# A change to a kernel

A Trainium2 kernel in raw Bass for eight cores. Each change is traced through the code before it is run; then its result is given, and at the end why.

## The inputs

From the reference program:

~~~python
kernel_name = 'mk_sandwich_d1_jaxref_1024_8fa582'
~~~

The reference program's inputs, by name, type and shape, before any split over the cores:

~~~text
L0_attn_x: float32 [8, 4096, 1024]
L0_ffn_slot_init: float32 [64, 1024]
L0_ffn_w1: float32 [2048, 512]
L0_ffn_b1: float32 [512]
L0_ffn_w2: float32 [512, 64]
L0_ffn_b2: float32 [64]
L0_ffn_tau: float32 [1]
L0_ffn_Wih: float32 [3072, 1024]
L0_ffn_Whh: float32 [3072, 1024]
L0_ffn_bih: float32 [3072]
L0_ffn_bhh: float32 [3072]
L0_ffn_wq: float32 [1024, 256]
L0_ffn_bq: float32 [256]
L0_ffn_wk: float32 [1024, 256]
L0_ffn_bk: float32 [256]
L0_ffn_wv: float32 [1024, 1024]
L0_ffn_bv: float32 [1024]
L0_ffn_ln_g: float32 [1024]
L0_ffn_ln_b: float32 [1024]
L0_ffn_wvp: float32 [1024, 1024]
L0_ffn_bvp: float32 [1024]
L0_ffn_wo: float32 [1024, 1024]
L0_ffn_bo: float32 [1024]
~~~

## The kernel

This version passes the check below. Parts that the changes do not touch are left out, as marked.

~~~python
import numpy as np
import ml_dtypes
import concourse.bass as bass
import concourse.mybir as mybir
from concourse.bass_utils import run_bass_kernel_spmd
from contextlib import ExitStack
F32 = mybir.dt.float32
BF16 = mybir.dt.bfloat16
AF = mybir.ActivationFunctionType
OP = mybir.AluOpType
AX = mybir.AxisListType.X
P = 128
NT = 32
NP = NT // 2
D = 1024
H = 512
NS = 64
DQ = 256
EPS = 1e-5
ROOT_EPS = EPS ** 0.5
NCORES = 8
NX1 = 5
NPAIRED = 12
NX3 = 8
GC = 4
NW = 3
NSP = 4
NMID = 3
NCHUNK = 52
NG = NCHUNK // GC
ROWS = ("bhr", "bhz", "bhn", "bir", "biz", "bin", "bv", "bvp", "g", "b", "bo")
NROW = 2 * len(ROWS)
SELECT = {"r": ("bhr", "bir"), "z": ("bhz", "biz"), "hn": ("bhn",), "in": ("bin",), "bv": ("bv",),
          "bvp": ("bvp",), "g": ("g",), "b": ("b",), "bo0": 0, "bo1": 1}
NSEL = len(SELECT)
def _build():
    nc = bass.Bass("TRN2", target_bir_lowering=False, dynamic_dma_scratch_size=4096)
    def din(name, shp, dt=F32):
        return nc.dram_tensor(name, shp, dt, kind="ExternalInput").ap()
    x_d = din("x", [NT * P, D])
    out_d = nc.dram_tensor("out", [NT * P, D], F32, kind="ExternalOutput").ap()
    w1a_d = din("w1a", [GC, P, D])
    w1b_d = din("w1b", [GC, P, D])
    w2_d = din("w2", [P, 4 * NS])
    b1_d = din("b1", [H])
    b2_d = din("b2", [NS])
    tau_d = din("tau", [1])
    st_d = din("slotT", [P, 8 * NS])
    spk_d = din("slotP", [P, H])
    whh_d = din("whh", [3, 2, GC, P, D])
    wmid_d = din("wmid", [NG, GC, P, D])
    x2_d = nc.dram_tensor("x2", [2 * NSP * P, D], F32, kind="Internal").ap()
    rows_d = din("rows", [NROW, H])
    bqk_d = din("bqk", [P, 4])
    cmat_d = din("c_mat", [P, 4 * P], BF16)
    ce2_d = din("c_e2", [P, NT])
    cps_d = din("c_ps", [P, P])
    csel_d = din("c_sel", [NS, NSEL * P], BF16)
    x_r = x_d.rearrange("(j p) c -> p j c", p=P)
    out_r = out_d.rearrange("(j p) c -> p j c", p=P)
    x2_r = x2_d.rearrange("(j p) c -> p j c", p=P)
    def row(ap, n, parts):
        return ap.rearrange("(o j) -> o j", o=1).broadcast_to((parts, n))
    es = ExitStack()
    with es:
        sbt = lambda name, shp, dt=F32: es.enter_context(nc.sbuf_tensor(name, shp, dt))
        sem = lambda name: es.enter_context(nc.semaphore(name))
# ... lines 68 to 81 left out
        r3 = vr
        half = sbt("half", [P, 4])
        nb = sbt("nb", [P, NT])
        tmp = sbt("tmp", [P, 8])
        smT = sbt("smT", [P, 8], BF16)
        smf = sbt("smf", [P, 8])
        crow = sbt("crow", [P, H], BF16)
        brow = sbt("brow", [NS, H], BF16)
        csel = sbt("csel", [NS, NSEL * P], BF16)
        tau = sbt("tau_s", [P, 1])
        itau = sbt("itau", [P, 1])
        dnr = mv[:, 0:1]
        bn6 = sbt("bn6", [P, 24])
        bqk = sbt("bqk_s", [P, 4])
        wsl = sbt("wsl", [P, NW * GC * D], BF16)
        x1b = sbt("x1b", [P, NX1 * D], BF16)
        tri, upr, one, eye = (cmat[:, k * P:(k + 1) * P] for k in range(4))
        R0 = es.enter_context(nc.psum_tensor("R0", [P, D], F32))
        R1 = es.enter_context(nc.psum_tensor("R1", [P, D], F32))
        R2 = es.enter_context(nc.psum_tensor("R2", [P, D], F32))
        R3 = es.enter_context(nc.psum_tensor("R3", [P, D], F32))
        RR = [R0, R1, R2, R3]
        SI = R2[:, 0:H]
        XB = R2[:, H:D].bitcast(BF16)
        BA = R3[:, 0:H]
        BB = R3[:, H:D]
        SPARE = R0[:, H:D]
        DN = R1[:, 0:1]
        ea = ExitStack()
        sba = lambda name, shp, dt=F32: ea.enter_context(nc.sbuf_tensor(name, shp, dt))
# ... lines 112 to 117 left out
        eb = db
# ... lines 119 to 128 left out
        sbm = lambda name, shp, dt=F32: em.enter_context(nc.sbuf_tensor(name, shp, dt))
        msl = sbm("msl", [P, NMID * GC * D], BF16)
        spk = x1b[:, 4 * D:5 * D].bitcast(F32)
        c_ps = sbm("cps", [P, P])
        aT = sbm("aT", [P, NP * P], BF16)
        siT = sbm("siT", [P, H], BF16)
        svd = sbm("svd", [P, D], BF16)
        snb = svd[:, 0:H]
        snT = svd[:, H:D]
        vb = siT
        svT = x1b[:, 4 * D:5 * D]
        svf = wsl[:, 8 * D:10 * D].bitcast(F32)
# ... lines 141 to 144 left out
        sm = sbm("smx", [P, 16])
        st3 = sbm("st3", [P, 4])
        em.close()
        pr = gh[:, 0:H]
        pz = gh[:, H:D]
        hn = gh[:, D:D + H]
        yv = pr
        def xs(j):
            return sb_x[:, j * D:(j + 1) * D]
        def x1s(j):
            return x1b[:, (j % NX1) * D:(j % NX1 + 1) * D]
        def x3s(j):
            return x3b[:, (j % NX3) * D:(j % NX3 + 1) * D]
        def pair(p):
            return sb_x[:, 2 * p * D:2 * (p + 1) * D]
        def slot(g):
            if NW <= g < NW + NSP:
                return pair(g - NW).bitcast(BF16)
            ten, k = ((wsl, g) if g < NW else (x1b, 0) if g == 7 else (msl, g - 8) if g < 11 else (wsl, g - 11))
            return ten[:, k * GC * D:(k + 1) * GC * D]
        def wch(c):
            return slot(c // GC)[:, (c % GC) * D:(c % GC + 1) * D]
        xTv = xT[:].rearrange("p (u c t k) -> p u c t k", u=2, t=2, k=P)
        s_xin = {a: sem(f"xin{a}") for a in (0, 1, *range(2, NT, 2))}
        s_wm = [sem(f"wm{g}") for g in range(NG)]
# ... lines 170 to 173 left out
        (s_st, s_w1a, s_w1b, s_w2, s_cmat, s_e2, s_tau, s_b1, s_b2, s_sel, s_bqk, s_spk, s_ps, s_out) = (
            sem(f"d_{n}") for n in ("st", "w1a", "w1b", "w2", "cmat", "e2", "tau", "b1", "b2", "sel", "bqk",
                                    "spk", "ps", "out"))
        s_set, s_r1, s_s2, s_r3, s_x3 = (sem(n) for n in ("set", "r1", "s2", "r3", "x3"))
        s_x1 = [sem("x1even"), sem("x1odd")]
        s_bn, s_agg, s_var, s_x2, s_xT = (sem(n) for n in ("bn", "agg", "var", "x2", "xT"))
        s_log, s_top, s_low, s_dist, s_wgt, s_al = (sem(n) for n in ("log", "top", "low", "dist", "wgt", "al"))
        s_smT, s_bhi, s_brow, s_itau, s_csum, s_crow = (
            sem(n) for n in ("smT", "bhi", "brow", "itau", "csum", "crow"))
        s_cum, s_tr, s_hA, s_hB, s_lg, s_si, s_gate, s_c0 = (
            sem(n) for n in ("cum", "tr", "hA", "hB", "lg", "si", "gate", "c0"))
        s_sqc, s_sqx, s_gA, s_gB, s_exp, s_gh = (
            sem(n) for n in ("sqc", "sqx", "gA", "gB", "exp", "gh"))
        (s_dn, s_siT0, s_pr, s_pz, s_pn, s_alT, s_snT0, s_qk, s_sc, s_pv, s_ebT0, s_sco, s_gb, s_psm, s_yT0, s_pvp, s_svT0,
         s_po) = (sem("m_" + n) for n in ("dn", "siT0", "pr", "pz", "pn", "alT", "snT0", "qk", "sc", "pv", "ebT0", "sco",
                                          "gb", "psm", "yT0", "pvp", "svT0", "po"))
        (s_siT, s_ebd0, s_gates, s_snT, s_qk1, s_soft, s_norm, s_yT, s_svT, s_mean, s_svd0) = (
            sem("m_" + n) for n in ("siT", "ebd0", "gates", "snT", "qk1", "soft", "norm", "yT", "svT", "mean", "svd0"))
        (s_tr_r, s_tr_z, s_tr_n, s_aT, s_eb, s_vb, s_svb, s_svT1, s_svf, s_svd1, s_yrs) = (
            sem("m_" + n) for n in ("tanh_r", "tanh_z", "tanh_n", "aT", "eb", "vb", "svb", "svT1", "svf", "svd1",
                                    "yrs"))
        s_tp, s_tq, s_tv, s_ts, s_tf = (sem("t_" + n) for n in ("prod", "sqr", "var", "scale", "sum"))
        def group(j):
            return j // 2 if j < NPAIRED else NPAIRED // 2 + (j - NPAIRED) // 4
        def group_size(j):
            return (2 if j % 2 else 0) if j < NPAIRED else (4 if j % 4 == 3 else 0)
        def xin(j):
            return s_xin[j if j < 2 else j - j % 2]
        FIRST, LAST = -4, NP + 6
        SPILL_AT = {4: 0, 5: 1, 6: 2, 7: 3}
        LOAD_AT = {8: (2,), 10: (0, 1), 11: (3,), 12: (4,), 13: (5,), 14: (6,)}
        GATE_AT = {5: 0, 7: 1, 9: 2}
        turns = list(range(2 * NSP, NT)) + list(range(2 * NSP))
        def by4(ap):
            return ap.rearrange("p (t s) -> p t s", s=NS)
        def sp_program(s):
            def load_x(a, n):
                s.dma_start(out=sb_x[:, a * D:(a + n) * D].rearrange("p (j c) -> p j c", c=D),
                            in_=x_r[:, a:a + n, :]).then_inc(s_xin[a], 16)
# ... lines 213 to 222 left out
            for i in range(FIRST, LAST):
                if i == NP:
                    s.dma_start(out=bqk[:], in_=bqk_d).then_inc(s_bqk, 16)
                    s.wait_ge(s_cum, NT)
                    s.dma_start(out=spk, in_=spk_d).then_inc(s_spk, 16)
# ... lines 228 to 239 left out
            s.wait_ge(s_sqx, NT)
            s.dma_start(out=c_ps[:], in_=cps_d).then_inc(s_ps, 16)
            for p in range(NSP):
                s.wait_ge(s_spill[p], 16)
                if p == 0:
                    s.wait_ge(s_pz, 2)
                elif p < 3:
                    s.wait_ge(s_pn, p)
                else:
                    s.wait_ge(s_qk, 1)
                s.wait_ge(s_wm[12], 16)
                s.dma_start(out=pair(p).rearrange("p (j c) -> p j c", c=D),
                            in_=x2_r[:, 2 * p:2 * p + 2, :]).then_inc(s_back[p], 16)
# ... lines 253 to 256 left out
        def pool_program(g):
            def load(name_sem, out, in_):
                g.dma_start(out=out, in_=in_).then_inc(name_sem, 16)
            def load_group(name_sem, out, in_):
                load(name_sem, out.rearrange("p (k c) -> p k c", c=D), in_.rearrange("k p c -> p k c"))
            def load_whh(n):
                for u in range(2):
                    load_group(s_whh[n][u], whh_at[n][:, u * GC * D:(u + 1) * GC * D], whh_d[n, u])
            def stats_pow(j):
                n = group_size(j)
                if n:
                    a = j - n + 1
                    g.wait_ge(s_var, group(j) + 1)
                    g.tensor_tensor(r1[:, a:j + 1], r1[:, a:j + 1], half[:, 0:n], op=OP.pow).then_inc(s_r1, 1)
            def make_x1(j):
                if not 0 <= j < NT:
                    return
                if j % (2 if j < NPAIRED else 4) == 0:
                    g.wait_ge(s_r1, group(j) + 1)
                if j >= NX1:
                    g.wait_ge(s_cum, j - NX1 + 3)
                g.tensor_scalar(x1s(j), xs(j), nm[:, j:j + 1], r1[:, j:j + 1],
                                op0=OP.add, op1=OP.mult).then_inc(s_x1[j % 2], 1)
            def scale2(j):
                if not 0 <= j < NT:
                    return
                g.wait_ge(s_sqc, j + 1)
                g.tensor_tensor(s2[:, j:j + 1], s2[:, j:j + 1], half[:, 0:1], op=OP.pow).then_inc(s_s2, 1)
            def make_x3(j):
# ... lines 286 to 296 left out
                g.tensor_scalar(x3s(j), xs(j), nm[:, j:j + 1], r3[:, j:j + 1],
                                op0=OP.add, op1=OP.mult).then_inc(s_x3, 1)
            load(s_st, sT[:], st_d)
            g.memset(rowf, 0.0).then_inc(s_set, 1)
# ... lines 301 to 309 left out
            for i in range(FIRST, LAST):
# ... lines 311 to 333 left out
                if i > 4 and 2 * i + 7 < NT:
                    stats_pow(2 * i + 7)
                if i <= 4 and 2 * i + 4 >= 0:
                    stats_pow(2 * i + 5 if i < 4 else 2 * i + 7)
                make_x1(2 * i + 4)
            g.wait_ge(s_hA, NP)
            load_group(s_wm[8], slot(8), wmid_d[8])
            g.wait_ge(s_lg, NP)
            load_group(s_wm[9], slot(9), wmid_d[9])
            g.wait_ge(s_si, NT)
            load_group(s_wm[10], slot(10), wmid_d[10])
            for n in (11, 12):
                g.wait_ge(s_pr, n - 10)
                load_group(s_wm[n], slot(n), wmid_d[n])
            g.wait_ge(s_norm, 8)
            g.tensor_tensor(sm[:, 10:11], sm[:, 9:10], half[:, 0:1], op=OP.pow).then_inc(s_yrs, 1)
            for u, j in enumerate(turns):
                g.wait_ge(s_tq, u + 1)
                g.tensor_scalar(s2[:, j:j + 1], sq[:, j:j + 1], EPS, 1.0, op0=OP.add, op1=OP.mult).then_inc(s_tv, 1)
                g.wait_ge(s_tv, u + 1)
                g.tensor_tensor(s2[:, j:j + 1], s2[:, j:j + 1], half[:, 0:1], op=OP.pow).then_inc(s_ts, 1)
        def dve_program(v):
            def stats(j):
                b = bn6[:, (j % 2) * 12:(j % 2) * 12 + 12]
# ... lines 358 to 363 left out
                if n:
# ... lines 365 to 368 left out
                    v.tensor_scalar(nb[:, a:j + 1], mvp[:, :, 0], -1.0 / 32.0, ROOT_EPS / 32.0,
                                    op0=OP.mult, op1=OP.add)
                    v.tensor_scalar(r1[:, a:j + 1], mvp[:, :, 1], EPS, None, op0=OP.add).then_inc(s_var, 1)
            def make_x2(j):
                if not 0 <= j < NT:
                    return
                v.wait_ge(s_s2, j + 1)
                v.scalar_tensor_tensor(xs(j), RR[j % 2][:], s2[:, j:j + 1], xs(j),
                                       op0=OP.mult, op1=OP.add).then_inc(s_x2, 1)
            def evac_t(j):
                if not 0 <= j < NT:
                    return
                v.wait_ge(s_tr, j + 1)
                v.tensor_copy(xTv[:, j // 2 % 2, :, j % 2, :],
                              XB.rearrange("p (c k) -> p c k", k=P)).then_inc(s_xT, 1)
            def top(i):
                if not 0 <= i < NP:
# ... lines 386 to 396 left out
                for t2 in range(2):
                    v.wait_ge(s_top, 2 * i + t2 + 1)
                    v.tensor_scalar(db[:, o + t2 * NS:o + (t2 + 1) * NS], lg[:, t2 * NS:(t2 + 1) * NS],
                                    m8[:, 8 * t2 + 7:8 * t2 + 8], -1e30, op0=OP.is_lt, op1=OP.mult).then_inc(s_low, 1)
                for t2 in range(2):
                    v.wait_ge(s_low, 2 * i + t2 + 1)
# ... lines 403 to 405 left out
            def weigh(i):
                if not (0 <= i < NP and i % 2):
                    return
                k = i // 2
                v.wait_ge(s_exp, k + 1)
                v.tensor_reduce(zb[:], by4(eb[:]), axis=AX, op=OP.add).then_inc(s_wgt, 1)
                v.wait_ge(s_wgt, 2 * k + 1)
                v.reciprocal(rz[:], zb[:]).then_inc(s_wgt, 1)
                v.wait_ge(s_wgt, 2 * k + 2)
                v.tensor_tensor(by4(alpha[:, 4 * k * NS:4 * (k + 1) * NS]), by4(eb[:]),
                                rz[:].unsqueeze(2).broadcast_to((P, 4, NS)), op=OP.mult).then_inc(s_al, 1)
            def slot_mean():
                v.wait_ge(s_st, 16)
                v.tensor_reduce(smf[:], by4(sT[:]), axis=AX, op=OP.add).then_inc(s_smT, 1)
                v.wait_ge(s_smT, 1)
                v.tensor_scalar(smT[:], smf[:], 1.0 / NS, None, op0=OP.mult).then_inc(s_smT, 1)
            def bias_rows():
                v.wait_ge(s_set, 4)
                v.wait_ge(s_rows[0], 16)
                v.wait_ge(s_rows[1], 16)
                v.tensor_copy(brow[0:32, :], rowf[0:32, :]).then_inc(s_brow, 1)
                v.tensor_copy(htb[32:64, H:D], rowf[32:64, :]).then_inc(s_bhi, 1)
                v.wait_ge(s_bhi, 1)
                v.tensor_tensor(brow[32:64, :], rowf[32:64, :], htb[32:64, H:D],
                                op=OP.subtract).then_inc(s_brow, 1)
            def tau_row():
                v.wait_ge(s_tau, 16)
                v.tensor_reduce(tmp[:, 0:1], tau[:], axis=AX, op=OP.max,
                                apply_absolute_value=True).then_inc(s_itau, 1)
                v.wait_ge(s_itau, 1)
                v.tensor_scalar(tmp[:, 1:2], tmp[:, 0:1], 0.1, None, op0=OP.add).then_inc(s_itau, 1)
                v.wait_ge(s_itau, 2)
                v.reciprocal(itau[:], tmp[:, 1:2]).then_inc(s_itau, 1)
            def const_row():
                v.wait_ge(s_c0, 1)
                v.wait_ge(s_b1, 16)
                v.tensor_tensor(b1r, SI[0:NS, :], b1r, op=OP.add).then_inc(s_csum, 1)
                v.wait_ge(s_csum, 1)
                v.tensor_copy(crow[0:1, :], b1r[0:1, :]).then_inc(s_crow, 1)
                v.tensor_copy(htb[32:33, 0:H], b1r[32:33, :]).then_inc(s_csum, 1)
                v.wait_ge(s_csum, 2)
                v.tensor_tensor(crow[32:33, :], b1r[32:33, :], htb[32:33, 0:H],
                                op=OP.subtract).then_inc(s_crow, 1)
            for i in range(FIRST, LAST):
# ... lines 450 to 474 left out
                make_x2(2 * i + 1)
            v.wait_ge(s_dn, 2)
            v.tensor_scalar(dnr, DN, 1e-8, None, op0=OP.add).then_inc(s_siT, 1)
            v.wait_ge(s_siT, 1)
            v.reciprocal(dnr, dnr).then_inc(s_siT, 1)
            v.wait_ge(s_siT, 2)
            v.wait_ge(s_si, NT)
            v.wait_ge(s_sqx, NT)
            v.tensor_scalar(snb, SI, dnr, None, op0=OP.mult).then_inc(s_siT, 1)
            def turned(dst, dup=1):
                xv = XB[:, 0:4 * P].rearrange("p (k h s) -> p k h s", h=2, s=NS)
                return dst.rearrange("p (h k u s) -> p k h u s", h=2, k=4, u=dup)[:, :, :, 0, :], xv
            v.memset(ebd[:], 0.0).then_inc(s_ebd0, 1)
            v.wait_ge(s_siT0, 1)
            v.tensor_copy(*turned(siT[:])).then_inc(s_siT, 1)
            v.wait_ge(s_pr, 2)
            v.wait_ge(s_gh, 3)
            v.tensor_tensor(pr, BA, pr, op=OP.add).then_inc(s_gates, 1)
            v.wait_ge(s_tr_r, 1)
            v.scalar_tensor_tensor(hn, pr, 1.0, hn, op0=OP.add, op1=OP.mult).then_inc(s_gates, 1)
            v.wait_ge(s_pz, 2)
            v.tensor_tensor(pz, BB, pz, op=OP.add).then_inc(s_gates, 1)
            v.wait_ge(s_pn, 2)
            v.wait_ge(s_gates, 2)
            v.scalar_tensor_tensor(hn, hn, 0.5, R0[:, 0:H], op0=OP.mult, op1=OP.add).then_inc(s_gates, 1)
            v.wait_ge(s_tr_z, 1)
            v.tensor_scalar(pr, pz, -0.5, 0.5, op0=OP.mult, op1=OP.add).then_inc(s_gates, 1)
            v.wait_ge(s_spk, 16)
            v.scalar_tensor_tensor(spk, pz, 1.0, spk, op0=OP.add, op1=OP.mult).then_inc(s_gates, 1)
            v.wait_ge(s_tr_n, 1)
            v.wait_ge(s_gates, 5)
            v.tensor_tensor(hn, hn, pr, op=OP.mult).then_inc(s_gates, 1)
            v.wait_ge(s_gates, 7)
            v.scalar_tensor_tensor(snb, spk, 0.5, hn, op0=OP.mult, op1=OP.add).then_inc(s_gates, 1)
            v.wait_ge(s_gates, 8)
            v.scalar_tensor_tensor(hn, spk, 0.5, hn, op0=OP.mult, op1=OP.add).then_inc(s_gates, 1)
            v.wait_ge(s_snT0, 1)
            v.tensor_copy(*turned(snT)).then_inc(s_snT, 1)
            v.wait_ge(s_qk, 1)
            v.wait_ge(s_bqk, 16)
            for k in range(2):
                v.tensor_scalar(qd[:, k * P:(k + 1) * P].rearrange("p (u s) -> p u s", s=NS),
                                R0[:, k * NS:(k + 1) * NS].unsqueeze(1).broadcast_to((P, 2, NS)), bqk[:, k:k + 1],
                                1.0 / 16.0, op0=OP.add, op1=OP.mult).then_inc(s_qk1, 1)
                v.tensor_scalar(kTs[:, k * NS:(k + 1) * NS], R0[:, (2 + k) * NS:(3 + k) * NS], bqk[:, 2 + k:3 + k],
                                None, op0=OP.add).then_inc(s_qk1, 1)
            v.wait_ge(s_sc, 1)
            v.tensor_reduce(sm[:, 0:1], R1[:, H:H + NS], axis=AX, op=OP.max).then_inc(s_soft, 1)
            v.wait_ge(s_soft, 1)
            v.tensor_scalar(sm[:, 1:2], sm[:, 0:1], -1.0, None, op0=OP.mult).then_inc(s_soft, 1)
            v.wait_ge(s_eb, 2)
            v.reciprocal(sm[:, 3:4], sm[:, 2:3]).then_inc(s_soft, 1)
            v.wait_ge(s_ebT0, 1)
            v.tensor_copy(ebT[:], XB[:, 0:P]).then_inc(s_soft, 1)
            v.wait_ge(s_sco, 1)
            v.wait_ge(s_soft, 3)
            v.wait_ge(s_gates, 9)
            v.scalar_tensor_tensor(yv, BB, sm[:, 3:4], hn, op0=OP.mult, op1=OP.add).then_inc(s_norm, 1)
            v.wait_ge(s_norm, 1)
            v.bn_stats(bn6[:, 0:6], yv).then_inc(s_norm, 1)
            v.wait_ge(s_norm, 2)
            v.bn_aggr(st3[:, 0:2], bn6[:, 0:6]).then_inc(s_norm, 1)
            v.wait_ge(s_norm, 3)
            v.tensor_tensor(st3[:, 2:3], st3[:, 0:1], st3[:, 0:1], op=OP.mult).then_inc(s_norm, 1)
            v.wait_ge(s_psm, 1)
            v.tensor_copy(sm[:, 4:7], R1[:, H:H + 3]).then_inc(s_norm, 1)
            v.wait_ge(s_norm, 5)
            v.tensor_scalar(sm[:, 7:8], sm[:, 4:5], -1.0, None, op0=OP.mult).then_inc(s_norm, 1)
            v.wait_ge(s_norm, 6)
            v.scalar_tensor_tensor(sm[:, 8:9], sm[:, 4:5], sm[:, 7:8], sm[:, 6:7],
                                   op0=OP.mult, op1=OP.add).then_inc(s_norm, 1)
            v.wait_ge(s_norm, 7)
            v.scalar_tensor_tensor(sm[:, 9:10], sm[:, 5:6], EPS, sm[:, 8:9],
                                   op0=OP.add, op1=OP.add).then_inc(s_norm, 1)
            v.wait_ge(s_gb, 2)
            v.scalar_tensor_tensor(yv, yv, sm[:, 7:8], SI, op0=OP.add, op1=OP.mult).then_inc(s_norm, 1)
            v.wait_ge(s_norm, 9)
            v.wait_ge(s_yrs, 1)
            v.scalar_tensor_tensor(snb, yv, sm[:, 10:11], R1[:, 0:H], op0=OP.mult, op1=OP.add).then_inc(s_norm, 1)
            v.wait_ge(s_yT0, 1)
            v.tensor_copy(*turned(siT[:])).then_inc(s_yT, 1)
            v.wait_ge(s_svT0, 1)
            v.tensor_copy(*turned(svT, 2)).then_inc(s_svT, 1)
            v.wait_ge(s_svf, 2)
            v.tensor_scalar(sm[:, 13:14], sm[:, 11:12], sm[:, 12:13], -1.0 / D,
                            op0=OP.add, op1=OP.mult).then_inc(s_mean, 1)
            v.wait_ge(s_mean, 1)
            v.tensor_scalar(svd[:, 0:H], svf[:, 0:H], sm[:, 13:14], None, op0=OP.add).then_inc(s_svd0, 1)
            for u, j in enumerate(turns):
                v.wait_ge(s_ts, u + 1)
                if j < 2 * NSP and j % 2 == 0:
                    v.wait_ge(s_back[j // 2], 16)
                v.scalar_tensor_tensor(xs(j), RR[u % 4][:], s2[:, j:j + 1], xs(j),
                                       op0=OP.mult, op1=OP.add).then_inc(s_tf, 1)
        def act_program(a):
            def load(name_sem, out, in_):
                a.dma_start(out=out, in_=in_).then_inc(name_sem, 16)
            def sq_c(j):
                if not 0 <= j < NT:
                    return
                if j == 0:
                    a.wait_ge(s_e2, 16)
                else:
                    a.wait_ge(s_sqc, j)
                a.wait_ge(s_cum, j + 1)
                a.activation(junk[:, 0:D], RR[j % 2][:], AF.Square, scale=1.0 / 32.0, bias=c_e2[:, j:j + 1],
                             accum_out=sq[:, j:j + 1]).then_inc(s_sqc, 1)
            def sq_x(j):
                if not 0 <= j < NT:
                    return
                a.wait_ge(s_x2, j + 1)
                if j:
                    a.wait_ge(s_sqx, j)
                a.activation(junk[:, D:2 * D], xs(j), AF.Square, scale=1.0 / 32.0, bias=nb[:, j:j + 1],
                             accum_out=vr[:, j:j + 1]).then_inc(s_sqx, 1)
            def gelu_a(i):
                if 0 <= i < NP:
                    a.wait_ge(s_hA, i + 1)
                    a.activation(htb[:, 0:H], BA, AF.Gelu).then_inc(s_gA, 1)
            def gelu_b(i):
                if 0 <= i < NP:
                    a.wait_ge(s_hB, i + 1)
                    a.activation(htb[:, H:D], BB, AF.Gelu).then_inc(s_gB, 1)
            def exps(i):
                if not (0 <= i < NP and i % 2):
                    return
                k = i // 2
                a.preload_act_table(AF.Exp)
                if k == 0:
                    a.wait_ge(s_itau, 3)
                a.wait_ge(s_dist, 4 * k + 4)
                a.activation(eb[:], db[:], AF.Exp, scale=itau[:]).then_inc(s_exp, 1)
                if k < NT // 4 - 1:
                    a.preload_act_table(AF.Gelu)
# ... lines 609 to 620 left out
            for i in range(FIRST, LAST):
                sq_c(2 * i)
                gelu_b(i - 3)
                if i in GATE_AT:
                    n = GATE_AT[i]
                    a.wait_ge(s_gate, n + 1)
                    a.activation(gh[:, n * H:(n + 1) * H], BB, AF.Identity).then_inc(s_gh, 1)
                gelu_a(i - 3)
                sq_x(2 * i - 1)
# ... lines 630 to 634 left out
            a.wait_ge(s_gates, 1)
            a.activation(pr, pr, AF.Tanh, scale=0.5).then_inc(s_tr_r, 1)
            a.wait_ge(s_gates, 3)
            a.activation(pz, pz, AF.Tanh, scale=0.5).then_inc(s_tr_z, 1)
            a.wait_ge(s_gates, 4)
            a.activation(hn, hn, AF.Tanh).then_inc(s_tr_n, 1)
            def keep_alpha_t(q):
                a.wait_ge(s_alT, q + 1)
                a.activation(aT[:, 4 * q * P:4 * (q + 1) * P], SPARE.bitcast(BF16)[:, 0:4 * P],
                             AF.Identity).then_inc(s_aT, 1)
            keep_alpha_t(0)
            keep_alpha_t(1)
            keep_alpha_t(2)
            a.wait_ge(s_soft, 2)
            for h in range(2):
                a.activation(ebd[h * NS:(h + 1) * NS, h * NS:(h + 1) * NS], R1[h * NS:(h + 1) * NS, H:H + NS], AF.Exp,
                             bias=sm[h * NS:(h + 1) * NS, 1:2],
                             accum_out=sm[h * NS:(h + 1) * NS, 2:3]).then_inc(s_eb, 1)
            keep_alpha_t(3)
            a.wait_ge(s_pv, 2)
            a.activation(vb[:], BA, AF.Identity).then_inc(s_vb, 1)
            a.wait_ge(s_pvp, 2)
            a.activation(vb[:], BA, AF.Identity).then_inc(s_svb, 1)
            a.wait_ge(s_svT, 1)
            a.activation(svT.rearrange("p (h k u s) -> p k h u s", h=2, k=4, u=2)[:, :, :, 1, :],
                         XB[:, 0:4 * P].rearrange("p (k h s) -> p k h s", h=2, s=NS), AF.Identity).then_inc(s_svT1, 1)
            for h in range(2):
                a.wait_ge(s_po, h + 1)
                a.activation(svf[:, h * H:(h + 1) * H], R0[:, h * H:(h + 1) * H], AF.Identity,
                             accum_out=sm[:, 11 + h:12 + h]).then_inc(s_svf, 1)
            a.wait_ge(s_mean, 1)
            a.activation(svd[:, H:D], svf[:, H:D], AF.Identity, bias=sm[:, 13:14]).then_inc(s_svd1, 1)
            for u, j in enumerate(turns):
                a.wait_ge(s_tp, u + 1)
                if u:
                    a.wait_ge(s_tq, u)
                a.activation(svT, RR[u % 4][:], AF.Square, scale=1.0 / 32.0,
                             accum_out=sq[:, j:j + 1]).then_inc(s_tq, 1)
        def pe_program(e):
            def cumsum(j):
                if not 0 <= j < NT:
                    return
                R = RR[j % 2]
                if j >= 2:
                    e.wait_ge(s_x2, j - 1)
                    for h in range(2):
                        e.matmul(R[:, h * H:(h + 1) * H], upr, x1s(j - 2)[:, h * H:(h + 1) * H],
                                 start=False, stop=False, skip_group_check=True)
                if j >= 1:
                    for h in range(2):
                        e.matmul(R[:, h * H:(h + 1) * H], one, x1s(j - 1)[:, h * H:(h + 1) * H],
                                 start=(j == 1), stop=False, skip_group_check=True)
                else:
                    e.wait_ge(s_cmat, 16)
                e.wait_ge(s_x1[j % 2], j // 2 + 1)
                e.matmul(R[:, 0:H], tri, x1s(j)[:, 0:H], start=(j == 0), stop=True, skip_group_check=True)
                e.matmul(R[:, H:D], tri, x1s(j)[:, H:D], start=(j == 0), stop=True,
                         skip_group_check=True).then_inc(s_cum, 1)
            def trans(j):
                if not 0 <= j < NT:
                    return
                e.wait_ge(s_x3, j + 1)
                if j % 2:
                    e.wait_ge(s_xT, j)
                for dc in range(8):
                    t = e.transpose(XB[:, dc * P:(dc + 1) * P], x3s(j)[:, dc * P:(dc + 1) * P], eye)
                t.then_inc(s_tr, 1)
            def hidden(i, bank, jcs):
                for q, jc in enumerate(jcs):
                    ob = bank[:, q * 2 * P:(q + 1) * 2 * P]
                    for dc in range(8):
                        e.matmul(ob, w1a[:, dc * H + jc * P:dc * H + (jc + 1) * P],
                                 xT[:, (8 * (i % 2) + dc) * 2 * P:(8 * (i % 2) + dc + 1) * 2 * P],
                                 start=(q == 0 and dc == 0), stop=False, skip_group_check=True)
                    if i == 0 and q == 0:
                        e.wait_ge(s_crow, 2)
                    t = e.matmul(ob, crow[:, jc * P:(jc + 1) * P], one.unsqueeze(1).broadcast_to((P, 2, P)),
                                 start=False, stop=True, skip_group_check=True)
                return t
            def hidden_a(i):
                if not 0 <= i < NP:
                    return
                if i >= 1:
                    e.wait_ge(s_dist, 2 * i)
                hidden(i, BA, (0, 1)).then_inc(s_hA, 1)
            def hidden_b(i):
                if not 0 <= i < NP:
                    return
                e.wait_ge(s_xT, 2 * i + 2)
                if i == 0:
                    e.wait_ge(s_w1a, 16)
                if i + 2 in GATE_AT:
                    e.wait_ge(s_gh, GATE_AT[i + 2] + 1)
                hidden(i, BB, (2, 3)).then_inc(s_hB, 1)
            def logits(i):
                if not 0 <= i < NP:
# ... lines 731 to 741 left out
            def slot_in(j):
                if not 0 <= j < NT:
                    return
                if j % 4 == 0:
                    e.wait_ge(s_al, j // 4 + 1)
                for h in range(2):
                    t = e.matmul(SI[h * NS:(h + 1) * NS, :], alpha[:, j * NS:(j + 1) * NS],
                                 x3s(j)[:, h * H:(h + 1) * H], start=(j == 0), stop=(j == NT - 1),
                                 skip_group_check=True)
                t.then_inc(s_si, 1)
            def add_rows(out, what, first=True):
                k = list(SELECT).index(what)
                return e.matmul(out, csel[:, k * P:(k + 1) * P], brow[:], start=first, stop=False,
                                skip_group_check=True)
            def gate_h(g):
# ... lines 757 to 761 left out
                for dc in range(8):
                    if dc % GC == 0:
                        e.wait_ge(s_whh[g][dc // GC], 16)
                    for h in range(2):
                        t = e.matmul(BB[h * NS:(h + 1) * NS, :], sT[:, dc * NS:(dc + 1) * NS],
# ... lines 767 to 769 left out
            def const_sum():
                e.wait_ge(s_w1b, 16)
                e.wait_ge(s_smT, 2)
                for dc in range(8):
                    t = e.matmul(SI[0:NS, :], smT[:, dc:dc + 1].broadcast_to((P, NS)), w1b[:, dc * H:(dc + 1) * H],
                                 start=(dc == 0), stop=(dc == 7))
                t.then_inc(s_c0, 1)
            def busy(n, bank):
                for _ in range(n):
                    e.matmul(bank, one, cmat[:], start=True, stop=True, skip_group_check=True)
            def weight_sum(tiles):
                for j in tiles:
                    for h in range(2):
                        t = e.matmul(DN[h * NS:(h + 1) * NS, :], alpha[:, j * NS:(j + 1) * NS], one[:, 0:1],
                                     start=(j == 0), stop=(j == NT - 1), skip_group_check=True)
                t.then_inc(s_dn, 1)
            for i in range(FIRST, LAST):
                if i == 2:
# ... lines 788 to 800 left out
                cumsum(2 * i + 1)
                logits(i - 3)
                slot_in(2 * i - 10)
                slot_in(2 * i - 9)
                hidden_b(i - 2)
                trans(2 * i - 2)
                cumsum(2 * i + 2)
                hidden_a(i - 2)
            busy(8, SPARE)
            def proj(bank, lhs, c0, done, first=False):
                for dc in range(8):
                    if dc % GC == 0:
                        e.wait_ge(s_wm[(c0 + dc) // GC], 16)
                    for h in range(2):
                        t = e.matmul(bank[h * NS:(h + 1) * NS, :], lhs[:, dc * NS:(dc + 1) * NS],
                                     wch(c0 + dc)[:, h * H:(h + 1) * H], start=(first and dc == 0),
                                     stop=(dc == 7), skip_group_check=True)
                    if dc % GC == GC - 1:
                        t.then_inc(done, 1)
            def alpha_t(q):
                if q:
                    e.wait_ge(s_aT, q)
                for k in range(4):
                    t = e.transpose(SPARE.bitcast(BF16)[:, k * P:(k + 1) * P],
                                    alpha[:, (4 * q + k) * P:(4 * q + k + 1) * P], eye)
                t.then_inc(s_alT, 1)
            def turn(src, done):
                for k in range(4):
                    t = e.transpose(XB[:, k * P:(k + 1) * P], src[:, k * P:(k + 1) * P], eye)
                t.then_inc(done, 1)
            e.wait_ge(s_siT, 3)
            turn(snb, s_siT0)
            e.wait_ge(s_siT, 4)
            proj(BA, siT, 0, s_pr, True)
            proj(BB, siT, 8, s_pz, True)
            add_rows(R0[:, 0:H], "in")
            proj(R0[:, 0:H], siT, 16, s_pn)
            alpha_t(0)
            e.wait_ge(s_gates, 3)
            busy(2, BB)
            alpha_t(1)
            busy(2, BB)
            e.wait_ge(s_gates, 8)
            turn(snb, s_snT0)
            e.wait_ge(s_snT, 1)
            e.wait_ge(s_wm[6], 16)
            for m in range(4):
                for dc in range(8):
                    o = (dc % 2) * H + m * P
                    t = e.matmul(R0[:, m * NS:(m + 1) * NS], wch(24 + dc // 2)[:, o:o + P],
                                 snT[:, dc * NS:(dc + 1) * NS], start=(m == 0 and dc == 0), stop=(dc == 7),
                                 skip_group_check=True)
            t.then_inc(s_qk, 1)
            alpha_t(2)
            busy(3, BB)
            e.wait_ge(s_qk1, 4)
            e.matmul(R1[:, H:H + NS], qd[:, 0:P], kTs[:, 0:NS], start=True, stop=False)
            e.matmul(R1[:, H:H + NS], qd[:, P:2 * P], kTs[:, NS:2 * NS], start=False, stop=True).then_inc(s_sc, 1)
            add_rows(BA, "bv")
            proj(BA, snT, 28, s_pv)
            e.wait_ge(s_eb, 2)
            e.wait_ge(s_ebd0, 1)
            e.transpose(XB[:, 0:P], ebd[:], eye).then_inc(s_ebT0, 1)
            alpha_t(3)
            busy(2, BB)
            e.wait_ge(s_soft, 4)
            e.wait_ge(s_vb, 1)
            e.matmul(BB, ebT[:], vb[:], start=True, stop=True).then_inc(s_sco, 1)
            add_rows(SI, "g").then_inc(s_gb, 1)
            add_rows(R1[:, 0:H], "b").then_inc(s_gb, 1)
            e.wait_ge(s_aT, 4)
            busy(4, SPARE)
            e.wait_ge(s_norm, 4)
            e.wait_ge(s_ps, 16)
            e.matmul(R1[:, H:H + 3], c_ps[:], st3[:, 0:3], start=True, stop=True).then_inc(s_psm, 1)
            busy(14, SPARE)
            e.wait_ge(s_norm, 10)
            turn(snb, s_yT0)
            busy(3, SPARE)
            add_rows(BA, "bvp")
            e.wait_ge(s_yT, 1)
            proj(BA, siT, 36, s_pvp)
            busy(3, SPARE)
            e.wait_ge(s_svb, 1)
            turn(vb, s_svT0)
            busy(4, SPARE)
            for h in range(2):
                add_rows(R0[:, h * H:(h + 1) * H], f"bo{h}")
            e.wait_ge(s_svT, 1)
            e.wait_ge(s_svT1, 1)
            for h in range(2):
                for dc in range(8):
                    if dc % GC == 0:
                        e.wait_ge(s_wm[(44 + dc) // GC], 16)
                    t = e.matmul(R0[:, h * H:(h + 1) * H], svT[:, dc * P:(dc + 1) * P],
                                 wch(44 + dc)[:, h * H:(h + 1) * H], start=False, stop=(dc == 7),
                                 skip_group_check=True)
                t.then_inc(s_po, 1)
            e.wait_ge(s_svd0, 1)
            e.wait_ge(s_svd1, 1)
            for u, j in enumerate(turns):
                R = RR[u % 4]
                r = (j % 2) * NS
                if u >= 4:
# ... lines 905 to 911 left out
        def _(s):
            sp_program(s)
        @blk.gpsimd
        def _(g):
            pool_program(g)
        @blk.vector
        def _(v):
            dve_program(v)
        @blk.scalar
        def _(a):
            act_program(a)
        @blk.tensor
        def _(e):
            pe_program(e)
# ... lines 926 to 944 left out
def _chunks(w):
    return np.ascontiguousarray(w.reshape(8, P, w.shape[1]))
def kernel(**inputs):
# ... lines 948 to 956 left out
    wqk = np.concatenate([f["wq"], f["wk"]], axis=1)
    wmid = np.concatenate(
        [_chunks(np.ascontiguousarray(wihT[:, g * D:(g + 1) * D])) for g in range(3)]
        + [wqk.reshape(4, 2, P, H).transpose(0, 2, 1, 3).reshape(4, P, D)]
        + [_chunks(f[k]) for k in ("wv", "wvp", "wo")], axis=0)
    shared = {
        "w1a": two(f["w1"][:D]), "w1b": two(f["w1"][D:]), "w2": pm(f["w2"]),
        "b1": f["b1"], "b2": f["b2"], "tau": f["tau"],
        "slotT": pm(np.ascontiguousarray(f["slot_init"].T)),
        "slotP": np.concatenate([f["slot_init"][:, :H], f["slot_init"][:, H:]], axis=0),
        "whh": np.stack([_chunks(whhT[:, g * D:(g + 1) * D]) for g in range(3)]).reshape(3, 2, GC, P, D),
        "wmid": np.ascontiguousarray(wmid).reshape(NG, GC, P, D),
        "rows": np.concatenate([f["bhh"], f["bih"]] + [f[k] for k in ("bv", "bvp", "ln_g", "ln_b", "bo")])
        .reshape(NROW, H),
        "bqk": np.ascontiguousarray(np.concatenate([f["bq"].reshape(2, P), f["bk"].reshape(2, P)]).T),
        "c_mat": cm, "c_e2": e2, "c_ps": ps, "c_sel": sel,
    }
    in_maps = [dict(shared, x=np.ascontiguousarray(x[c])) for c in range(NCORES)]
    res = run_bass_kernel_spmd(nc, in_maps, core_ids=list(range(NCORES)))
    return np.stack([r["out"] for r in res.results], axis=0)
~~~

## The check

Each version is built for the chip and then run in the instruction-level simulator with its race detector on. The run must end, and the outputs must be finite and agree with the reference within bounds. A version can fail by a data race, a semaphore race, a deadlock, NaN or inf, wrong values, a read of memory that it has not written, or a refusal by the build. The simulator fills memory that was never written with NaN and refuses most reads of bytes that still belong to an earlier tile.

## Change 1, to the kernel above

~~~diff
--- before.py
+++ after.py
@@ -28,10 +28,10 @@
 NMID = 3
 NCHUNK = 52
 NG = NCHUNK // GC
-ROWS = ("bhr", "bhz", "bhn", "bir", "biz", "bin", "bv", "bvp", "g", "b", "bo")
+ROWS = ("bhr", "bhz", "bhn", "bir", "biz", "bin", "bv", "g", "b", "bo")
 NROW = 2 * len(ROWS)
 SELECT = {"r": ("bhr", "bir"), "z": ("bhz", "biz"), "hn": ("bhn",), "in": ("bin",), "bv": ("bv",),
-          "bvp": ("bvp",), "g": ("g",), "b": ("b",), "bo0": 0, "bo1": 1}
+          "g": ("g",), "b": ("b",), "bo0": 0, "bo1": 1}
 NSEL = len(SELECT)
 def _build():
     nc = bass.Bass("TRN2", target_bir_lowering=False, dynamic_dma_scratch_size=4096)
@@ -51,7 +51,7 @@
     wmid_d = din("wmid", [NG, GC, P, D])
     x2_d = nc.dram_tensor("x2", [2 * NSP * P, D], F32, kind="Internal").ap()
     rows_d = din("rows", [NROW, H])
-    bqk_d = din("bqk", [P, 4])
+    bqk_d = din("bqk", [P, 12])
     cmat_d = din("c_mat", [P, 4 * P], BF16)
     ce2_d = din("c_e2", [P, NT])
     cps_d = din("c_ps", [P, P])
@@ -92,7 +92,7 @@
         itau = sbt("itau", [P, 1])
         dnr = mv[:, 0:1]
         bn6 = sbt("bn6", [P, 24])
-        bqk = sbt("bqk_s", [P, 4])
+        bqk = sbt("bqk_s", [P, 12])
         wsl = sbt("wsl", [P, NW * GC * D], BF16)
         x1b = sbt("x1b", [P, NX1 * D], BF16)
         tri, upr, one, eye = (cmat[:, k * P:(k + 1) * P] for k in range(4))
@@ -184,13 +184,12 @@
             sem(n) for n in ("cum", "tr", "hA", "hB", "lg", "si", "gate", "c0"))
         s_sqc, s_sqx, s_gA, s_gB, s_exp, s_gh = (
             sem(n) for n in ("sqc", "sqx", "gA", "gB", "exp", "gh"))
-        (s_dn, s_siT0, s_pr, s_pz, s_pn, s_alT, s_snT0, s_qk, s_sc, s_pv, s_ebT0, s_sco, s_gb, s_psm, s_yT0, s_pvp, s_svT0,
-         s_po) = (sem("m_" + n) for n in ("dn", "siT0", "pr", "pz", "pn", "alT", "snT0", "qk", "sc", "pv", "ebT0", "sco",
-                                          "gb", "psm", "yT0", "pvp", "svT0", "po"))
+        (s_dn, s_siT0, s_pr, s_pz, s_pn, s_alT, s_snT0, s_qk, s_sc, s_pv, s_ebT0, s_sco, s_gb, s_psm, s_yT0, s_pvp, s_po) = (sem("m_" + n) for n in ("dn", "siT0", "pr", "pz", "pn", "alT", "snT0", "qk", "sc", "pv", "ebT0", "sco",
+                                          "gb", "psm", "yT0", "pvp", "po"))
         (s_siT, s_ebd0, s_gates, s_snT, s_qk1, s_soft, s_norm, s_yT, s_svT, s_mean, s_svd0) = (
             sem("m_" + n) for n in ("siT", "ebd0", "gates", "snT", "qk1", "soft", "norm", "yT", "svT", "mean", "svd0"))
-        (s_tr_r, s_tr_z, s_tr_n, s_aT, s_eb, s_vb, s_svb, s_svT1, s_svf, s_svd1, s_yrs) = (
-            sem("m_" + n) for n in ("tanh_r", "tanh_z", "tanh_n", "aT", "eb", "vb", "svb", "svT1", "svf", "svd1",
+        (s_tr_r, s_tr_z, s_tr_n, s_aT, s_eb, s_vb, s_msq, s_svf, s_svd1, s_yrs) = (
+            sem("m_" + n) for n in ("tanh_r", "tanh_z", "tanh_n", "aT", "eb", "vb", "msq", "svf", "svd1",
                                     "yrs"))
         s_tp, s_tq, s_tv, s_ts, s_tf = (sem("t_" + n) for n in ("prod", "sqr", "var", "scale", "sum"))
         def group(j):
@@ -345,7 +344,7 @@
             for n in (11, 12):
                 g.wait_ge(s_pr, n - 10)
                 load_group(s_wm[n], slot(n), wmid_d[n])
-            g.wait_ge(s_norm, 8)
+            g.wait_ge(s_norm, 6)
             g.tensor_tensor(sm[:, 10:11], sm[:, 9:10], half[:, 0:1], op=OP.pow).then_inc(s_yrs, 1)
             for u, j in enumerate(turns):
                 g.wait_ge(s_tq, u + 1)
@@ -481,10 +480,11 @@
             v.wait_ge(s_si, NT)
             v.wait_ge(s_sqx, NT)
             v.tensor_scalar(snb, SI, dnr, None, op0=OP.mult).then_inc(s_siT, 1)
-            def turned(dst, dup=1):
+            def turned(dst):
                 xv = XB[:, 0:4 * P].rearrange("p (k h s) -> p k h s", h=2, s=NS)
-                return dst.rearrange("p (h k u s) -> p k h u s", h=2, k=4, u=dup)[:, :, :, 0, :], xv
+                return dst.rearrange("p (h k s) -> p k h s", h=2, k=4), xv
             v.memset(ebd[:], 0.0).then_inc(s_ebd0, 1)
+            v.memset(st3[:, 3:4], EPS).then_inc(s_ebd0, 1)
             v.wait_ge(s_siT0, 1)
             v.tensor_copy(*turned(siT[:])).then_inc(s_siT, 1)
             v.wait_ge(s_pr, 2)
@@ -537,24 +537,25 @@
             v.wait_ge(s_norm, 3)
             v.tensor_tensor(st3[:, 2:3], st3[:, 0:1], st3[:, 0:1], op=OP.mult).then_inc(s_norm, 1)
             v.wait_ge(s_psm, 1)
-            v.tensor_copy(sm[:, 4:7], R1[:, H:H + 3]).then_inc(s_norm, 1)
+            v.tensor_scalar(sm[:, 7:8], R1[:, H:H + 1], -1.0, None, op0=OP.mult).then_inc(s_norm, 1)
             v.wait_ge(s_norm, 5)
-            v.tensor_scalar(sm[:, 7:8], sm[:, 4:5], -1.0, None, op0=OP.mult).then_inc(s_norm, 1)
-            v.wait_ge(s_norm, 6)
-            v.scalar_tensor_tensor(sm[:, 8:9], sm[:, 4:5], sm[:, 7:8], sm[:, 6:7],
+            v.wait_ge(s_msq, 1)
+            v.scalar_tensor_tensor(sm[:, 9:10], R1[:, H:H + 1], sm[:, 7:8], sm[:, 8:9],
                                    op0=OP.mult, op1=OP.add).then_inc(s_norm, 1)
-            v.wait_ge(s_norm, 7)
-            v.scalar_tensor_tensor(sm[:, 9:10], sm[:, 5:6], EPS, sm[:, 8:9],
-                                   op0=OP.add, op1=OP.add).then_inc(s_norm, 1)
             v.wait_ge(s_gb, 2)
             v.scalar_tensor_tensor(yv, yv, sm[:, 7:8], SI, op0=OP.add, op1=OP.mult).then_inc(s_norm, 1)
-            v.wait_ge(s_norm, 9)
+            v.wait_ge(s_norm, 7)
             v.wait_ge(s_yrs, 1)
             v.scalar_tensor_tensor(snb, yv, sm[:, 10:11], R1[:, 0:H], op0=OP.mult, op1=OP.add).then_inc(s_norm, 1)
             v.wait_ge(s_yT0, 1)
             v.tensor_copy(*turned(siT[:])).then_inc(s_yT, 1)
-            v.wait_ge(s_svT0, 1)
-            v.tensor_copy(*turned(svT, 2)).then_inc(s_svT, 1)
+            for m in range(2):
+                v.wait_ge(s_pvp, m + 1)
+                v.tensor_tensor(svT[:, m * GC * P:(m + 1) * GC * P].rearrange("p (k u s) -> p k u s", u=2, s=NS),
+                                (BA, BB)[m][:, 0:GC * NS].rearrange("p (k s) -> p k s", s=NS)
+                                .unsqueeze(2).broadcast_to((P, GC, 2, NS)),
+                                bqk[:, 4 + m * GC:4 + (m + 1) * GC].unsqueeze(2).unsqueeze(3)
+                                .broadcast_to((P, GC, 2, NS)), op=OP.add).then_inc(s_svT, 1)
             v.wait_ge(s_svf, 2)
             v.tensor_scalar(sm[:, 13:14], sm[:, 11:12], sm[:, 12:13], -1.0 / D,
                             op0=OP.add, op1=OP.mult).then_inc(s_mean, 1)
@@ -650,14 +651,11 @@
                 a.activation(ebd[h * NS:(h + 1) * NS, h * NS:(h + 1) * NS], R1[h * NS:(h + 1) * NS, H:H + NS], AF.Exp,
                              bias=sm[h * NS:(h + 1) * NS, 1:2],
                              accum_out=sm[h * NS:(h + 1) * NS, 2:3]).then_inc(s_eb, 1)
-            keep_alpha_t(3)
             a.wait_ge(s_pv, 2)
             a.activation(vb[:], BA, AF.Identity).then_inc(s_vb, 1)
-            a.wait_ge(s_pvp, 2)
-            a.activation(vb[:], BA, AF.Identity).then_inc(s_svb, 1)
-            a.wait_ge(s_svT, 1)
-            a.activation(svT.rearrange("p (h k u s) -> p k h u s", h=2, k=4, u=2)[:, :, :, 1, :],
-                         XB[:, 0:4 * P].rearrange("p (k h s) -> p k h s", h=2, s=NS), AF.Identity).then_inc(s_svT1, 1)
+            keep_alpha_t(3)
+            a.wait_ge(s_psm, 2)
+            a.activation(sm[:, 8:9], BA[:, 0:1], AF.Identity).then_inc(s_msq, 1)
             for h in range(2):
                 a.wait_ge(s_po, h + 1)
                 a.activation(svf[:, h * H:(h + 1) * H], R0[:, h * H:(h + 1) * H], AF.Identity,
@@ -807,8 +805,8 @@
                 cumsum(2 * i + 2)
                 hidden_a(i - 2)
             busy(8, SPARE)
-            def proj(bank, lhs, c0, done, first=False):
-                for dc in range(8):
+            def proj(bank, lhs, c0, done, a=0, b=8, first=False):
+                for dc in range(a, b):
                     if dc % GC == 0:
                         e.wait_ge(s_wm[(c0 + dc) // GC], 16)
                     for h in range(2):
@@ -828,18 +826,18 @@
                 for k in range(4):
                     t = e.transpose(XB[:, k * P:(k + 1) * P], src[:, k * P:(k + 1) * P], eye)
                 t.then_inc(done, 1)
+            add_rows(R0[:, 0:H], "in")
             e.wait_ge(s_siT, 3)
             turn(snb, s_siT0)
             e.wait_ge(s_siT, 4)
-            proj(BA, siT, 0, s_pr, True)
-            proj(BB, siT, 8, s_pz, True)
-            add_rows(R0[:, 0:H], "in")
+            proj(BA, siT, 0, s_pr, first=True)
+            proj(BB, siT, 8, s_pz, first=True)
             proj(R0[:, 0:H], siT, 16, s_pn)
             alpha_t(0)
             e.wait_ge(s_gates, 3)
             busy(2, BB)
             alpha_t(1)
-            busy(2, BB)
+            add_rows(BA, "bv")
             e.wait_ge(s_gates, 8)
             turn(snb, s_snT0)
             e.wait_ge(s_snT, 1)
@@ -852,12 +850,11 @@
                                  skip_group_check=True)
             t.then_inc(s_qk, 1)
             alpha_t(2)
-            busy(3, BB)
+            proj(BA, snT, 28, s_pv, 0, GC)
             e.wait_ge(s_qk1, 4)
             e.matmul(R1[:, H:H + NS], qd[:, 0:P], kTs[:, 0:NS], start=True, stop=False)
             e.matmul(R1[:, H:H + NS], qd[:, P:2 * P], kTs[:, NS:2 * NS], start=False, stop=True).then_inc(s_sc, 1)
-            add_rows(BA, "bv")
-            proj(BA, snT, 28, s_pv)
+            proj(BA, snT, 28, s_pv, GC, 8)
             e.wait_ge(s_eb, 2)
             e.wait_ge(s_ebd0, 1)
             e.transpose(XB[:, 0:P], ebd[:], eye).then_inc(s_ebT0, 1)
@@ -869,29 +866,37 @@
             add_rows(SI, "g").then_inc(s_gb, 1)
             add_rows(R1[:, 0:H], "b").then_inc(s_gb, 1)
             e.wait_ge(s_aT, 4)
+            e.wait_ge(s_ps, 16)
+            e.wait_ge(s_ebd0, 2)
+            e.matmul(BA[:, 0:1], c_ps[:], st3[:, 3:4], start=True, stop=False, skip_group_check=True)
             busy(4, SPARE)
+            e.wait_ge(s_norm, 3)
+            e.matmul(R1[:, H:H + 1], c_ps[:], st3[:, 0:1], start=True, stop=True).then_inc(s_psm, 1)
+            e.matmul(BA[:, 0:1], c_ps[:], st3[:, 1:2], start=False, stop=False, skip_group_check=True)
             e.wait_ge(s_norm, 4)
-            e.wait_ge(s_ps, 16)
-            e.matmul(R1[:, H:H + 3], c_ps[:], st3[:, 0:3], start=True, stop=True).then_inc(s_psm, 1)
-            busy(14, SPARE)
-            e.wait_ge(s_norm, 10)
-            turn(snb, s_yT0)
-            busy(3, SPARE)
-            add_rows(BA, "bvp")
-            e.wait_ge(s_yT, 1)
-            proj(BA, siT, 36, s_pvp)
-            busy(3, SPARE)
-            e.wait_ge(s_svb, 1)
-            turn(vb, s_svT0)
-            busy(4, SPARE)
+            e.matmul(BA[:, 0:1], c_ps[:], st3[:, 2:3], start=False, stop=True, skip_group_check=True).then_inc(s_psm, 1)
+            busy(8, SPARE)
             for h in range(2):
                 add_rows(R0[:, h * H:(h + 1) * H], f"bo{h}")
-            e.wait_ge(s_svT, 1)
-            e.wait_ge(s_svT1, 1)
+            e.wait_ge(s_norm, 8)
+            turn(snb, s_yT0)
+            busy(3, BB)
+            e.wait_ge(s_wm[9], 16)
+            e.wait_ge(s_wm[10], 16)
+            e.wait_ge(s_yT, 1)
+            for m in range(8):
+                for dc in range(8):
+                    t = e.matmul((BA, BB)[m // GC][:, m % GC * NS:(m % GC + 1) * NS], wch(36 + dc)[:, m * P:(m + 1) * P],
+                                 siT[:, dc * NS:(dc + 1) * NS], start=(m % GC == 0 and dc == 0), stop=(dc == 7),
+                                 skip_group_check=True)
+                if m % GC == GC - 1:
+                    t.then_inc(s_pvp, 1)
+            busy(2, SI)
             for h in range(2):
                 for dc in range(8):
                     if dc % GC == 0:
                         e.wait_ge(s_wm[(44 + dc) // GC], 16)
+                        e.wait_ge(s_svT, dc // GC + 1)
                     t = e.matmul(R0[:, h * H:(h + 1) * H], svT[:, dc * P:(dc + 1) * P],
                                  wch(44 + dc)[:, h * H:(h + 1) * H], start=False, stop=(dc == 7),
                                  skip_group_check=True)
@@ -966,9 +971,9 @@
         "slotP": np.concatenate([f["slot_init"][:, :H], f["slot_init"][:, H:]], axis=0),
         "whh": np.stack([_chunks(whhT[:, g * D:(g + 1) * D]) for g in range(3)]).reshape(3, 2, GC, P, D),
         "wmid": np.ascontiguousarray(wmid).reshape(NG, GC, P, D),
-        "rows": np.concatenate([f["bhh"], f["bih"]] + [f[k] for k in ("bv", "bvp", "ln_g", "ln_b", "bo")])
+        "rows": np.concatenate([f["bhh"], f["bih"]] + [f[k] for k in ("bv", "ln_g", "ln_b", "bo")])
         .reshape(NROW, H),
-        "bqk": np.ascontiguousarray(np.concatenate([f["bq"].reshape(2, P), f["bk"].reshape(2, P)]).T),
+        "bqk": np.ascontiguousarray(np.concatenate([f["bq"].reshape(2, P), f["bk"].reshape(2, P), f["bvp"].reshape(8, P)]).T),
         "c_mat": cm, "c_e2": e2, "c_ps": ps, "c_sel": sel,
     }
     in_maps = [dict(shared, x=np.ascontiguousarray(x[c])) for c in range(NCORES)]
~~~

### Trace

1. The diff in order.
- Constants: "bvp" leaves `ROWS` and `SELECT`; NROW goes 22 to 20, NSEL 11 to 10. `bqk` grows from 4 to 12 columns, DRAM and SBUF.
- Semaphores: `s_svT0`, `s_svb`, `s_svT1` go; `s_msq` comes.
- Pool: the wait before the pow becomes `s_norm` 6.
- DVE: `turned` loses `dup`; a memset of `st3[:, 3:4]` adds to `s_ebd0`; the norm chain is shortened; svT comes from a biased add out of BA and BB.
- ACT: `keep_alpha_t(3)` moves after vb; `sm[:, 8:9]` is copied from BA; the svb and svT1 copies go.
- PE: `proj` gets a range; the "in" and "bv" rows move earlier; three accumulating matmuls go to `BA[:, 0:1]`; vp is computed transposed in BA and BB; busy blocks move.
- Host: `rows` loses bvp; `bqk` gains it.

2. Names. The first semaphore tuple has 17 targets and 17 strings, the one with `s_msq` has 10 and 10. Every printed use of a removed name is removed. `proj` calls now say `first=True` by keyword, so True does not land in `a`. `_consts` (csel) and the row load are left out; the printed `rows` array has 4·6 (bhh and bih are 3D each: 12 rows) plus 4 vectors of 2 rows = 20, equal to NROW. `add_rows` indexes `list(SELECT)`, which shrinks with NSEL.

3. Early `add_rows(R0[:, 0:H], "in")`. Could it overwrite a cumsum still being read? The last even tile is j=30, read by `sq_c(30)` and `make_x2(30)`. `make_x2(30)` waits `s_s2` 31, which follows `sq_c(30)`. PE has waited `s_x2` 30 in cumsum(31), which covers x2 only through j=29. That alone is insufficient, so a further line is needed: `trans(31)` waits `s_x3` 32, and x3(31) reads `xs(31)` and r3, which is `vr`, produced by `sq_x(31)` after `s_x2` 32. The exact wait in `make_x3` is left out, but that data chain and DVE order put x2(30) earlier. The neighbouring `busy(8, SPARE)`, already before it, is behind the same chain. `start=True` then holds for `proj(..., 16)`; between them PE writes XB, BA and BB only. Closed.

4. "bv" early into BA. BA was last read by `v.tensor_tensor(pr, BA, pr...)`, gates 1; PE has waited `s_gates` 3. Next BA writers are `proj(BA, snT, 28, s_pv, 0, GC)` and `(GC, 8)`, both with start False. dc 0 to 3 wait wm[7] and increment once; dc 4 to 7 wait wm[8] and bring `s_pv` to 2. Nothing between writes BA, so the partial sum survives (qk is R0, scores are R1). Closed.

5. ACT reorder: can it deadlock? ACT needs `s_pv` 2 before vb. PE reaches that after `s_qk1` 4 without needing ACT beyond `s_aT` 2 in `alpha_t(2)`, satisfied earlier. PE then waits `s_eb` 2 (ACT, already issued), runs `alpha_t(3)` with `s_aT` 3, waits `s_soft` 4 and `s_vb` 1. ACT then keeps q=3 and PE's `s_aT` 4 passes. vb aliases siT, whose PE readers precede `s_pv`. No cycle.

6. The st3 memset. `s_ebd0` is 1 after ebd, 2 after st3; both come from VectorE, whose queue is strict FIFO by the Trainium skill's TensorE page. PE waits 1 for ebd and 2 for column 3. st3 shares reused memory; the memset sits behind `s_si` NT and `s_sqx` NT, beside the ebd memset. `bn_aggr` writes columns 0:2 and the product column 2, so column 3 survives. The lines allocating the earlier phase are left out.

7. Norm count by hand: yv 1, bn_stats 2, bn_aggr 3, square 4, sm7 5, sm9 6, yv 7, snb 8. Pool waits 6, so sm9 is ready. DVE waits 5 before using sm7, 7 before the second yv. PE waits 8 before `turn(snb, s_yT0)`. All agree.

8. Values. The old chain gave sm9 = avg var + EPS − mean² + avg(mean²). The new one sums c_ps·EPS, c_ps·var and c_ps·mean² in `BA[:, 0:1]`. Does c_ps have rows that sum to 1? Its left-out definition must average, because the old code used c_ps·mean directly as the mean of yv. So the EPS column yields EPS. BA's first matmul has start True, the other two False, and no BA write lies between (busy goes to SPARE), so the skill's PSUM rule of first_mm then accumulate is met. ACT copies BA after `s_psm` 2; DVE computes mean·(−mean)+sm8. Same value.

9. Ordering here. PE overwrites BA after `s_vb` 1, so ACT's vb read is done. DVE reads `R1[:, H:H+1]` after `s_psm` 1; PE's next R1 write is in the final turns, after the svd0 chain. sm8 is read after `s_msq` 1. The later BA start waits `s_yT` 1, behind norm 8, yrs, norm 6, msq 1, so ACT's read is finished. PE reading st3 column 0 while DVE writes column 2 touches different bytes. One PSUM tensor input per VectorE instruction: `R1` in the sm9 op, `SI` in yv. Legal.

10. vp transposed. m=0: out `BA[:, 0:64]`, stationary `wch(36+dc)[:, 0:128]`, moving `siT[:, dc*64..]`, start at dc=0. m=1 start False: the bits for columns 64 to 127 were cleared by m=0, so dc=0 overwrites. m=3 increments `s_pvp` to 1; m=4 starts BB; m=7 gives 2. Weights are groups 9 and 10, both waited. DVE reads BA while PE writes BB, separate banks. `busy(3, BB)` precedes, and BB's last reader (yv, norm 1) is behind norm 8. `busy(2, SI)` follows the SI read at norm 7.

11. svT layout. The old index was h·512+k·128+u·64+s with dc=4h+k. The new one writes m·512+k·128+u·64+s for chunk 4m+k, both u halves. The bias column is 4+4m+k, equal to bvp.reshape(8,P).T shifted by 4. Operands are [128, 4, 2, 64] with zero steps, one PSUM and one SBUF; DVE waited `s_bqk` 16 earlier. Does anyone else use those bytes? svT aliases spk, last read by DVE at gates 9. Output matmuls wait `s_svT` 1 for dc 0 to 3, 2 for dc 4 to 7.

12. bo rows in R0 come earlier, after `busy(8, SPARE)`; later busy calls avoid R0, so the rows survive. R0's qk data was read before `s_qk1` 4; SPARE was released by `s_aT` 4. Final turns reuse R3 after PE's own `s_svT` 2 wait, and R0 after svd0 and svd1.

13. Weighing: no fault found in the printed lines. The riskiest new access is the BA column, shared by ACT's copy and the vp matmuls; `e.wait_ge(s_yT, 1)` closes it through norm 8 and `s_msq`. Remaining doubt lies in the left-out selector construction and memory overlay. The forecast is a pass.

Verdict before the run: it passes the check (chance of passing: 86 in 100).

### Result

The version passed the check. It also gave the right result on a Trainium2 chip.

## Why change 1 passed

A near version failed with a data race:

~~~text
PsumBankConflict: PSUM bank conflict (core 0): DVE READ(R3) and the earlier PE WRITE(R3) both use PSUM bank 6, partitions 0-31, and nothing orders them: the earlier instruction is PE instruction #1573 and engine DVE is only synchronized with PE instructions through #1546.
Prior Instruction I-3642 :  PE Matmult out=[dt.float32@R3_set+448:[[1024, 128], [1, 64]]] in=[dt.bfloat16@siT_set+128:[[512, 128], [1, 64]], dt.bfloat16@msl_set+7040:[[12288, 128], [1, 128]]] start_tensor_calc=False stop_tensor_calc=False tile_size=(128, 128) tile_position=(0, 0) 
[cut]
~~~

From that version to this one:

~~~diff
--- before.py
+++ after.py
@@ -553,5 +553,5 @@
                 v.wait_ge(s_pvp, m + 1)
                 v.tensor_tensor(svT[:, m * GC * P:(m + 1) * GC * P].rearrange("p (k u s) -> p k u s", u=2, s=NS),
-                                BA[:, m * GC * NS:(m + 1) * GC * NS].rearrange("p (k s) -> p k s", s=NS)
+                                (BA, BB)[m][:, 0:GC * NS].rearrange("p (k s) -> p k s", s=NS)
                                 .unsqueeze(2).broadcast_to((P, GC, 2, NS)),
                                 bqk[:, 4 + m * GC:4 + (m + 1) * GC].unsqueeze(2).unsqueeze(3)
@@ -887,10 +887,10 @@
             for m in range(8):
                 for dc in range(8):
-                    t = e.matmul(BA[:, m * NS:(m + 1) * NS], wch(36 + dc)[:, m * P:(m + 1) * P],
-                                 siT[:, dc * NS:(dc + 1) * NS], start=(m == 0 and dc == 0), stop=(dc == 7),
+                    t = e.matmul((BA, BB)[m // GC][:, m % GC * NS:(m % GC + 1) * NS], wch(36 + dc)[:, m * P:(m + 1) * P],
+                                 siT[:, dc * NS:(dc + 1) * NS], start=(m % GC == 0 and dc == 0), stop=(dc == 7),
                                  skip_group_check=True)
                 if m % GC == GC - 1:
                     t.then_inc(s_pvp, 1)
-            busy(2, BB)
+            busy(2, SI)
             for h in range(2):
                 for dc in range(8):
~~~

The easiest place to break is the hand-over of the transposed vp in two halves. `s_pvp` reaches 1 after m=3, and VectorE then reads half 0 while TensorE still runs m=4 to 7. `(BA, BB)[m // GC]` puts those later outputs in the other bank, and `start=(m % GC == 0 and dc == 0)` opens each bank's own group.

In the near version both halves lay in BA. The message's write at `R3_set+448` is m=7 (7·64); `siT_set+128` is dc=2, and `msl_set+7040` = 4096+2048+896 agrees. That is the 27th matmul after m=3, dc=7, so #1573 − 27 = #1546: exactly the point VectorE knows through `s_pvp` 1. The reader is therefore likely the m=0 `tensor_tensor`. Its columns 0 to 255 differ from 448, yet the bank is the same.

The deciding rule is in the message and in the Trainium skill's PSUM page: two engines on one bank and quadrant must be ordered, whatever the addresses. The skill page calls it a hardware error; the near version on the chip: not run.

`busy(2, SI)` replaces `busy(2, BB)` for the same reason, since VectorE reads BB after `s_pvp` 2. That line alone: not run.

The trace in hindsight. The forecast was right. Step 10 decided it: "DVE reads BA while PE writes BB, separate banks" is the very point the near version lost. Step 10 also covered `busy(2, SI)` through the SI read at norm 7. Three details of the trace are false, though none bears on the verdict. Step 1 has NSEL going from 11 to 10, but `SELECT` goes from ten entries to nine. Step 2 writes 4·6 where bhh and bih give 2·6, the 12 rows it then uses. Step 7 puts the wait for norm 7 before the second yv, but that operation itself makes count 7, and the wait stands before the snb operation that reads it. Step 13 ranked the BA column first, though the near version's run broke at the vp halves.

Step 3 leaned on the left-out lines of `make_x3`, and step 8 inferred an averaging `c_ps` from its use. The pass settles the values for the simulator and the chip run, and with them the doubt about selector construction and overlay in step 13.

To carry over. When a result is handed to VectorE in parts while TensorE still produces the rest, check that the parts lie in different PSUM banks or at least different quadrants, not merely different columns, and check the filler matmuls that follow as well.
